# Two-layer graph autoencoder with residual, then top-2 mixture-of-experts feed-forward

A Trainium2 kernel in Tile, and a series of changes to it. Each change is traced through the code, then its result is given.

`sorted_path` computes the whole result with fixed edge windows and bounded expert lists, and leaves in `flag` whether something was missed; only then does `tc.If(missed == 1)` run `general_path`, which computes the result again and stores it into `out`. For the graph, the Vector engine builds one-hot rows and the Tensor engine counts edges and applies two propagation layers in PSUM. For the experts, Pool and the Tensor engine sort the 1024 token entries into eleven lists: one of 128 slots for each of eight experts, and three shared ones for the overflow. `deliver` adds the weighted rows to `out` with accumulating indirect DMAs from the Pool queue; an unfilled slot is aimed at a row from `TOK` on, in one of `ASIDE` = 5 blocks of 128 rows. Tile derives waits from the recorded accesses, and `deliver` treats each pair of deliveries by hand with `order` or `tc.declare_no_dep`.

## The inputs

The reference program's inputs, by name, type and shape:

~~~text
x: float32 [1250, 512]
src: int32 [41250]
dst: int32 [41250]
L0_gnn_W1: float32 [128, 512]
L0_gnn_b1: float32 [128]
L0_gnn_W2: float32 [64, 128]
L0_gnn_b2: float32 [64]
L0_gnn_Wd1: float32 [128, 64]
L0_gnn_bd1: float32 [128]
L0_gnn_Wd2: float32 [256, 128]
L0_gnn_bd2: float32 [256]
L0_gnn_Wd3: float32 [512, 256]
L0_gnn_bd3: float32 [512]
L0_ffn_expert_weights: float32 [512, 2]
L0_ffn_expert_indices: int32 [512, 2]
L0_ffn_w1: float32 [8, 512, 256]
L0_ffn_w2: float32 [8, 256, 512]
~~~

## The kernel

This version passes the check below. Parts that the changes do not touch are left out, as marked.

~~~python
from contextlib import ExitStack
import concourse.bass as bass
import concourse.tile as tile
from concourse import mybir
from concourse.masks import make_identity
from concourse._compat import with_exitstack
F32 = mybir.dt.float32
F16 = mybir.dt.float16
BF16 = mybir.dt.bfloat16
U16 = mybir.dt.uint16
I32 = mybir.dt.int32
AF = mybir.ActivationFunctionType
OP = mybir.AluOpType
P = 128
LN_EPS = 1e-5
def kernel_body(tc, *args):
    nc = tc.nc
    with tc.tile_pool(name="flag", bufs=1) as pool:
        flag = pool.tile([1, 1], I32, name="flag")
        earlier = sorted_path(tc, flag, *args)
        missed = nc.values_load(flag[0:1, 0:1], min_val=0, max_val=1)
        with tc.If(missed == 1):
            general_path(tc, earlier, *args)
GN = 6
SL = 256
WIN = 896
GB = 8
SG = 16
LATE = 2
TW = 16
CAP = 160
SHARED = ((0, 1, 2, 3), (4, 5, 6), (7,))
LAYER = (4, 8, 10, 12)
@with_exitstack
def sorted_path(
    ctx: ExitStack,
    tc: tile.TileContext,
    flag: bass.AP,
    x: bass.AP,
    src: bass.AP,
# ... lines 41 to 56 left out
):
    nc = tc.nc
    N, D = x.shape
    E = src.shape[0]
    HID = W1T.shape[1]
    LAT = W2T.shape[1]
    D1 = Wd1T.shape[1]
    D2 = Wd2T.shape[1]
    NT = (N + P - 1) // P
    KD = D // P
    K2 = D2 // P
    TOK, TOPK = ew.shape
    TT = TOK // P
    NE, _, FF = w1.shape
    KF = FF // P
    assert HID == P and D1 == P and D == 512 and TOK == 512 and 2 * LAT == P
    NG = (N + GN - 1) // GN
    LASTG = (NG - 1) // SG * SG
    CG = (NG + 1) // 2
    NK = GN * NT
    HT = SL // P
    assert HT == 2 and CG <= P and NT <= TW and GB * NK <= 512
    assert LATE * NT % 4 == 0 and NK % 4 == 0
    def rows(t):
        return min(P, N - t * P)
    NF = N // P
    chunks = [(c, min(512, N - c)) for c in range(0, N, 512)]
    WAHEAD = 3
    MORE = 2
    REST = CAP - P
    ST = NE + len(SHARED)
# ... lines 88 to 91 left out
    const = ctx.enter_context(tc.tile_pool(name="const", bufs=1))
    big = ctx.enter_context(tc.tile_pool(name="big", bufs=1))
    wring = ctx.enter_context(tc.tile_pool(name="wring", bufs=WAHEAD))
    work = ctx.enter_context(tc.tile_pool(name="work", bufs=2))
    dram = ctx.enter_context(tc.tile_pool(name="dram", bufs=1, space=bass.MemoryType.DRAM))
    held = ctx.enter_context(tc.tile_pool(name="held", bufs=len(chunks), space=bass.MemoryType.PSUM))
    graph_only = ctx.enter_context(ExitStack())
    graph = graph_only.enter_context(tc.tile_pool(name="graph", bufs=1))
    ohp = graph_only.enter_context(tc.tile_pool(name="ohp", bufs=3))
    accs = graph_only.enter_context(tc.tile_pool(name="accs", bufs=2, space=bass.MemoryType.PSUM))
    mixed = graph_only.enter_context(tc.tile_pool(name="mixed", bufs=3, space=bass.MemoryType.PSUM))
    def held_bank(name):
        return held.tile([P, 512], F32, tag="held", name=name)
    def bank(name):
        return mixed.tile([P, 512], F32, tag="mixed", name=name)
# ... lines 107 to 109 left out
    win = graph.tile([CG, 2, WIN], I32)
# ... lines 111 to 129 left out
    xs = big.tile([P, NT, D], F32)
    W1s = const.tile([P, KD, HID], F32)
    SOON = 5
    def load_x(t, q):
        q.dma_start(out=xs[: rows(t), t, :], in_=x[t * P : t * P + rows(t)])
# ... lines 135 to 138 left out
    ews = const.tile([P, TT, TOPK], F32)
    eis = const.tile([P, TT, TOPK], I32)
    nc.sync.dma_start(out=eis, in_=ei.rearrange("(t p) k -> p t k", p=P))
    nc.sync.dma_start(out=ews, in_=ew.rearrange("(t p) k -> p t k", p=P))
    gi = const.tile([CG, 2], F32)
# ... lines 144 to 146 left out
    iota_m = const.tile([P, P], F16)
# ... lines 148 to 150 left out
    iota_n = const.tile([P, GN, NT], F16)
# ... lines 152 to 159 left out
    ident = const.tile([P, P], F32)
    make_identity(nc, ident)
    node0 = const.tile([CG, 2], F32)
    nc.vector.tensor_scalar(node0, gi, float(GN), None, op0=OP.mult)
    first = const.tile([CG, 2], F32)
    nc.vector.tensor_scalar(first, gi, float(slope), float(half), op0=OP.mult, op1=OP.subtract)
    nc.vector.tensor_scalar(first, first, 0.0, float(last), op0=OP.max, op1=OP.min)
    lead = const.tile([CG, 2, 2], F32)
    nc.vector.tensor_scalar(lead[:, 0, :], gi, -float(GN), None, op0=OP.mult)
    nc.vector.tensor_scalar(lead[:, 1, :], gi, -float(GN * TW), None, op0=OP.mult)
    ones16 = const.tile([P, 1], F16)
    nc.vector.memset(ones16, 1.0)
    ones = const.tile([P, 1], F32)
    nc.vector.memset(ones, 1.0)
    eps = const.tile([P, 1], F32)
    nc.vector.memset(eps, LN_EPS)
    warm = const.tile([P, 1], F32)
    nc.scalar.activation(warm, eps, AF.Sqrt)
    ident16 = const.tile([P, P], F16)
    nc.vector.tensor_copy(ident16, ident)
    identb = const.tile([P, P], BF16)
    nc.vector.tensor_copy(identb, ident)
    mv = const.tile([P, NT, 2], F32)
    deg = const.tile([P, NT], F32)
    root = const.tile([P, NT], F32)
    dcol = const.tile([P, NT], F32)
    hs = graph.tile([P, NT, HID], F32)
    h2 = graph.tile([P, NT, LAT], F32)
# ... lines 188 to 195 left out
    lates = [graph.tile([P, SG, NK], F16, name=f"on1_{i}") for i in range(3)]
    for late in lates:
        nc.vector.memset(late, 0.0)
    iota_d = graph.tile([P, 2, HT * CG, GN], F16)
# ... lines 200 to 205 left out
    less = const.tile([CG, 2], F32)
    begin = const.tile([CG, 2], I32)
    sg = graph.tile([CG, 2, SL], I32)
    dg = graph.tile([CG, 2, SL], I32)
    winh = win.bitcast(U16).rearrange("p c (w two) -> p c w two", two=2)
    for c in range(2):
        junk = graph.tile([CG, WIN], F16, tag="junk", name=f"junk{c}")
# ... lines 213 to 236 left out
    PER = 512 // HID
    products = [held_bank(f"ph{j}") for j in range((NT + PER - 1) // PER)]
    def statistics(t):
        r = rows(t)
        st = work.tile([P, 6], F32, tag="st", name=f"st{t}")
        nc.vector.bn_stats(st[:r], xs[:r, t, :])
        nc.vector.bn_aggr(mv[:r, t, :], st[:r])
    xTs = {}
    centered = {}
    def center(t):
        r = rows(t)
        centered[t] = work.tile([P, D], F32, tag="xc", name=f"xc{t}")
        nc.scalar.activation(
            centered[t][:r], xs[:r, t, :], AF.Identity, bias=mv[:r, t, 0:1], scale=-1.0
        )
    def turned(t):
        r = rows(t)
        if t not in centered:
            center(t)
        xc = centered.pop(t)
        pt = bank(f"pt{t}").rearrange("p (k r) -> p k r", k=KD)
        for k in range(KD):
            nc.tensor.transpose(pt[:, k, :r], xc[:r, k * P : (k + 1) * P], ident[:r, :r])
        xTs[t] = work.tile([P, KD, P], F32, tag="xT", name=f"xT{t}")
        nc.scalar.copy(xTs[t][:, :, :r], pt[:, :, :r])
    def product(t):
        r = rows(t)
        xT = xTs.pop(t)
        to = products[t // PER][:r, (t % PER) * HID : (t % PER + 1) * HID]
        for k in range(KD):
            nc.tensor.matmul(to, xT[:, k, :r], W1s[:, k, :], start=(k == 0), stop=(k == KD - 1))
    keys_m = graph.tile([P, 2 * CG, HT, 4], F16)
    keys_n = graph.tile([P, 2 * CG, HT, 4], F16)
    keys_d = graph.tile([P, 2, HT * CG, 2], F16)
    def keys(c):
        def new(dt, name):
            return graph.tile([CG, SL], dt, tag=name, name=f"{name}{c}")
# ... lines 274 to 283 left out
    def more_keys(c, key_d, scaled):
        def new(dt, name):
            return graph.tile([CG, SL], dt, tag=name, name=f"{name}{c}")
# ... lines 287 to 316 left out
    line = dram.tile([NT * P], F32, name="line")
    drow = big.tile([P, N], F32)
    rrow = win.rearrange("p c w -> p (c w)").bitcast(F32)[0:1, :N]
    ohd = graph.tile([P, HT, 2 * CG, GN], F16)
    def degree_rows(c):
        nc.vector.tensor_tensor(
            ohd[:, :, c * CG : (c + 1) * CG].rearrange("p h g (a f) -> p h g a f", f=2),
            iota_d[:, c].rearrange("p (h g) (a f) -> p h g a f", h=HT, f=2),
            keys_d[:, c]
            .rearrange("p (h g) f -> p h g f", h=HT)
            .unsqueeze(3)
            .broadcast_to([P, HT, CG, GN // 2, 2]),
            op=OP.is_equal,
        )
# ... lines 331 to 347 left out
    def degree_row():
        for c, w in chunks:
            pr = bank(f"pr{c}")
            for h in range(HT):
                nc.tensor.matmul(
                    pr[0:1, :w], ones16, nodes[:, h, c : c + w], start=(h == 0), stop=(h == HT - 1)
                )
            nc.scalar.activation(rrow[:, c : c + w], pr[0:1, :w], AF.Sqrt, bias=ones[0:1])
    def degree_inverse():
        nc.vector.reciprocal(dcol, root)
        nc.vector.tensor_mul(dcol2, dcol, dcol)
        nc.sync.dma_start(out=line.rearrange("(t p) -> p t", p=P), in_=dcol)
        nc.sync.dma_start(
            out=drow, in_=bass.AP(tensor=line.tensor, offset=line.offset, ap=[[0, P], [1, N]])
        )
    cuts = []
    slot = [0]
    def cut(h, parts, name):
        r, n = h.shape[0], h.free_size()
        low = work.tile([P, 512], F32, tag="low32", name=f"low{name}")[:r, :n]
        low = low.rearrange("p (a b) -> p a b", b=h.shape[2])
        nc.scalar.copy(parts[0], h)
        def middle():
            nc.vector.tensor_sub(low, h, parts[0])
            nc.scalar.copy(parts[1], low)
            cuts.append((slot[0], lambda: nc.vector.tensor_sub(parts[2], low, parts[1])))
        cuts.append((slot[0], middle))
    def cut_on():
        ready = [c for c in cuts if c[0] < slot[0]][:2]
        for c in ready:
            cuts.remove(c)
            c[1]()
        slot[0] += 1
    hp = [graph.tile([P, NT, HID], BF16, name=f"hp{i}") for i in range(3)]
    scale = const.tile([P, NT], F32)
    dcol2 = const.tile([P, NT], F32)
    sd = const.tile([P, NT], F32)
    def deviations(a, b):
        nc.scalar.activation(sd[:, a:b], mv[:, a:b, 1], AF.Sqrt, bias=eps)
    def scales(a, b):
        nc.vector.reciprocal(scale[:, a:b], sd[:, a:b])
        nc.vector.scalar_tensor_tensor(
            scale[:, a:b], scale[:, a:b], -1.0, dcol[:, a:b], op0=OP.mult, op1=OP.mult
        )
# ... lines 392 to 402 left out
    T = big.tile([P, NT, NG * GN], BF16)
    supers = [(g, min(SG, NG - g)) for g in range(0, NG, SG)]
    def onehot(to, iota, key):
        n = iota.shape[1]
        j = key.shape[1]
        nc.vector.tensor_tensor(
            to.rearrange("p j (a f) -> p j a f", f=4),
            iota.rearrange("p (a f) -> p a f", f=4).unsqueeze(1).broadcast_to([P, j, n // 4, 4]),
            key.unsqueeze(2).broadcast_to([P, j, n // 4, 4]),
            op=OP.is_equal,
        )
    def source_rows(g0, ng):
        om = ohp.tile([P, SG * HT, P], F16, tag="om", name=f"om{g0}")
        km = keys_m.rearrange("p g h f -> p (g h) f")
        onehot(om[:, : ng * HT], iota_m, km[:, g0 * HT : (g0 + ng) * HT])
        return om
    def target_rows(g0, ng):
        on0 = ohp.tile([P, SG, NK], F16, tag="on0", name=f"on0_{g0}")
        onehot(on0[:, :ng], iota_n, keys_n[:, g0 : g0 + ng, 0, :])
        on1 = lates[g0 // SG % len(lates)]
        n0 = LATE * NT if g0 < LASTG else 0
        onehot(on1[:, :ng, n0:], iota_n[:, n0:], keys_n[:, g0 : g0 + ng, 1, :])
        return on0, on1
    def count(g0, ng, oh, at):
        om, on0, on1 = oh
        acc = accs.tile([P, 512], F32, tag="acc", name=f"acc{g0}")
# ... lines 429 to 445 left out
    def fill(n):
        for _ in range(min(n, len(pieces))):
            pieces.pop(0)()
    h1T = graph.tile([P, N], F32)
    h2hm = big.tile([P, NT, 2 * LAT], BF16)
    h2lo = big.tile([P, NT, LAT], BF16)
    def spread(ps, c, w, t, stationaries, start, stop, row0=0):
        r = rows(t)
        lo, hi = max(c, t * P), min(c + w, t * P + r)
        whole = [(s, m, T[:r, t, c : c + w], 0, w) for s, m in stationaries]
        loops = []
        if hi > lo:
            loop = identb[:r, lo - t * P : hi - t * P]
            loops = [(s, m, loop, lo - c, hi - c) for s, m in stationaries]
        order = whole + loops if start else loops + whole[::-1]
        for i, (s, m, moving, a, b) in enumerate(order):
            nc.tensor.matmul(
                ps[row0 : row0 + m, a:b],
                s[:r, t, :m],
                moving,
                start=start and i == 0,
                stop=stop and i == len(order) - 1,
            )
    def first_layer(c, w):
        box = {}
        def part(t):
            if t == 0:
                box["ps"] = bank(f"l1_{c}")
                nc.tensor.matmul(
                    box["ps"][:, :w], b1r, rrow[:, c : c + w], start=True, stop=False
                )
            spread(box["ps"], c, w, t, [(q, HID) for q in hp], False, t == NT - 1)
        def finish():
            nc.scalar.activation(h1T[:, c : c + w], box["ps"][:, :w], AF.Relu)
        def second():
            p2 = bank(f"p2_{c}")
            ts = range(c // P, NT if c + w == N else (c + w) // P)
            for t in ts:
                r = rows(t)
                j = (t - ts[0]) * LAT
                nc.tensor.matmul(
                    p2[:r, j : j + LAT], h1T[:, t * P : t * P + r], W2s, start=True, stop=True
                )
            for t in ts:
                r = rows(t)
                j = (t - ts[0]) * LAT
                nc.scalar.mul(h2[:r, t, :], p2[:r, j : j + LAT], dcol2[:r, t : t + 1])
            s = slice(ts[0], ts[-1] + 1)
            cut(h2[:, s, :], [h2hm[:, s, :LAT], h2hm[:, s, LAT:], h2lo[:, s, :]], f"g{c}")
        pieces.extend([lambda t=t: part(t) for t in range(NT)])
        pieces.append(finish)
        pieces.append(second)
    sums = {}
    def second_parts(c, w, ts, thick):
        def part(t):
            if t == 0 and thick:
                sums[c] = held_bank(f"l2_{c}")
            pair = (h2hm, 2 * LAT) if thick else (h2lo, LAT)
            row0 = 0 if thick else t % 2 * LAT
            spread(sums[c], c, w, t, [pair], t == 0 and thick, t == NT - 1 and thick, row0)
        return [lambda t=t: part(t) for t in ts]
    Wd2s = const.tile([P, D2], F32)
    Wd3s = const.tile([P, K2, D], F32)
    bd3s = const.tile([P, D], F32)
    first_w, second_w = {}, {}
    def ring_of(e):
        return wring if e % (WAHEAD + MORE) < WAHEAD else wpost
    def load_first(e):
        if e < NE:
            first_w[e] = ring_of(e).tile([P, KD, FF], F32, tag="w1", name=f"w1_{e}")
            nc.sync.dma_start(out=first_w[e], in_=w1[e].rearrange("(k p) f -> p k f", p=P))
    def load_second(e):
        if e < NE:
            second_w[e] = ring_of(e).tile([P, KF, D], F32, tag="w2", name=f"w2_{e}")
            nc.sync.dma_start(out=second_w[e], in_=w2[e].rearrange("(k p) f -> p k f", p=P))
    def load_expert(e):
        load_first(e)
        load_second(e)
# ... lines 524 to 542 left out
    W2s = const.tile([P, LAT], F32)
    nc.sync.dma_start(out=W2s, in_=W2T)
    Wd1s = const.tile([P, D1], F32)
    for k in range(2):
        nc.sync.dma_start(out=Wd1s[k * LAT : (k + 1) * LAT, :], in_=Wd1T)
    def column(a, n, name):
        t = const.tile([n, 1], F32, name=name)
        nc.sync.dma_start(out=t, in_=a.rearrange("(p o) -> p o", o=1))
        return t
    b1r = const.tile([1, HID], F32)
# ... lines 553 to 561 left out
    def weights():
        for e in range(WAHEAD):
            load_expert(e)
    bias1 = const.tile([P, 1], F32)
    def latent_bias():
        pb = bank("pb")
        nc.tensor.matmul(pb[:, 0:1], Wd1s[:LAT], b2s, start=True, stop=True)
        nc.scalar.activation(bias1, pb[:, 0:1], AF.Identity, bias=bd1s)
# ... lines 570 to 572 left out
    )
    deliveries = [("LH".index(x[0]), int(x[1:])) for x in steps.split() if x[0] in "LH"]
    ASIDE = 5
    assert TOK + ASIDE * P <= N
    BL = TT * TOPK
    oh = const.tile([P, BL, NE], F16)
    upto = const.tile([P, BL + 1, NE], F16)
    tri = const.tile([P, P], F16)
    every = const.tile([P, P], F16)
    ids = const.tile([P, BL], F32)
    info = const.tile([P, BL, 5], BF16)
    ranks = const.tile([P, BL, NE], F32)
    refused = const.tile([P, BL + TT], F32)
    at_row = graph.tile([P, BL, P], BF16)
    parts = const.tile([P, BL, 5, ST], BF16)
    lists = const.tile([P, 5, TOPK, ST], F32)
    row = const.tile([P, 1], F32)
    aside = const.tile([P, TOPK, ST], F32)
    tokens = const.tile([P, ST], I32)
    targets = const.tile([P, TOPK, ST], I32)
    wslot = const.tile([P, TOPK, ST], F32)
    pool = nc.gpsimd
    def router_pairs():
# ... lines 596 to 607 left out
        pool.iota(
            row, pattern=[[0, 1]], base=0, channel_multiplier=1, allow_small_or_imprecise_dtypes=True
        )
        pool.memset(aside, 0.0)
        for i, (k, j) in enumerate(deliveries):
            if i % ASIDE:
                pool.memset(aside[:, k, j : j + 1], float(i % ASIDE * P))
        pool.tensor_add(aside, aside, row.unsqueeze(2).broadcast_to([P, TOPK, ST]))
        e = const.tile([P, TT, TOPK], F32, name="e")
        diff = const.tile([P, TT], F32, name="diff")
        share = const.tile([P, TT, TOPK], F32, name="share")
        a = const.tile([P, TT], F32, name="wa")
        b = const.tile([P, TT], F32, name="wb")
        pool.tensor_copy(e, eis)
        pool.tensor_sub(diff, e[:, :, 0], e[:, :, 1])
        pair = ids.rearrange("p (t k) -> p t k", k=TOPK)
        pool.tensor_single_scalar(a, diff, 0.0, op=OP.max)
        pool.tensor_sub(pair[:, :, 0], e[:, :, 0], a)
        pool.tensor_add(pair[:, :, 1], e[:, :, 1], a)
        def chosen(to, w, op):
            pool.tensor_single_scalar(to, diff, 0.0, op=op)
            pool.tensor_mul(to, to, w)
        for k in range(TOPK):
            chosen(a, ews[:, :, k], OP.is_lt)
            chosen(b, ews[:, :, 1 - k], OP.is_gt)
            pool.tensor_add(share[:, :, k], a, b)
        total = const.tile([P, TT], F32, name="total")
        twice = const.tile([P, TOPK, TT], F32, name="twice")
        pool.tensor_add(total, ews[:, :, 0], ews[:, :, 1])
        pool.tensor_single_scalar(a, diff, 0.0, op=OP.is_equal)
        pool.tensor_single_scalar(b, e[:, :, 0], float(NE - 1), op=OP.is_equal)
        pool.tensor_mul(twice[:, 1, :], a, b)
        pool.tensor_sub(twice[:, 0, :], a, twice[:, 1, :])
        for k in range(TOPK):
            pool.tensor_mul(a, twice[:, k, :], total)
            pool.tensor_add(share[:, :, k], share[:, :, k], a)
            pool.tensor_single_scalar(a, twice[:, 1 - k, :], -float(2 * NE), op=OP.mult)
            pool.tensor_add(pair[:, :, k], pair[:, :, k], a)
        for b in range(BL):
            pool.tensor_scalar(
                oh[:, b, :], iota_m[:, :NE], ids[:, b : b + 1], None, op0=OP.is_equal
            )
        run = oh
        for i, step in enumerate((1, 2, 4)):
            to = upto[:, 1:] if step == 4 else const.tile([P, BL, NE], F16, name=f"run{i}")
            pool.tensor_copy(to[:, :step], run[:, :step])
            pool.tensor_add(to[:, step:], run[:, step:], run[:, : BL - step])
            run = to
        base = const.tile([P, BL], F32, name="base")
# ... lines 657 to 670 left out
    def router_ranks():
        pr = bank("pr")[:, : BL * NE]
        nc.tensor.matmul(
            pr, every, upto[:, :BL].rearrange("p b e -> p (b e)"), start=True, stop=False
        )
        nc.tensor.matmul(pr, tri, oh.rearrange("p b e -> p (b e)"), start=False, stop=True)
        nc.scalar.copy(ranks, pr.rearrange("p (b e) -> p b e", e=NE))
    def router_places():
# ... lines 679 to 684 left out
        def new(name):
            return const.tile([P, BL], F32, name=name)
        beyond, batch, chunk, at = new("beyond"), new("batch"), new("chunk"), new("at")
        pool.tensor_single_scalar(beyond, rank, float(P), op=OP.is_ge)
        pool.tensor_single_scalar(chunk, ids, -1.0, op=OP.mult)
        pool.tensor_scalar(at, ids, float(REST), -float(P), op0=OP.mult, op1=OP.add)
        for b in range(1, len(SHARED)):
            e0 = SHARED[b][0]
            pool.tensor_single_scalar(batch, ids, float(e0), op=OP.is_ge)
            pool.tensor_add(chunk, chunk, batch)
            pool.tensor_single_scalar(
                batch, batch, float(REST * (SHARED[b - 1][0] - e0)), op=OP.mult
            )
            pool.tensor_add(at, at, batch)
        pool.tensor_single_scalar(chunk, chunk, float(NE), op=OP.add)
        pool.tensor_mul(chunk, chunk, beyond)
        pool.tensor_add(chunk, chunk, ids)
        pool.tensor_mul(at, at, beyond)
        pool.tensor_add(at, at, rank)
        pool.tensor_single_scalar(refused[:, :BL], rank, float(CAP), op=OP.is_ge)
        chunks_of = chunk.rearrange("p (t k) -> p t k", k=TOPK)
        pool.tensor_sub(refused[:, BL:], chunks_of[:, :, 0], chunks_of[:, :, 1])
        pool.tensor_single_scalar(refused[:, BL:], refused[:, BL:], 0.0, op=OP.is_equal)
        none = new("none")
        pool.tensor_single_scalar(none, refused[:, :BL], float(ST), op=OP.mult)
        pool.tensor_add(chunk, chunk, none)
        pool.tensor_single_scalar(none[:, :TT], refused[:, BL:], float(2 * ST), op=OP.mult)
        pool.tensor_add(chunks_of[:, :, 1], chunks_of[:, :, 1], none[:, :TT])
        in_chunk = const.tile([P, BL, ST], BF16, name="in_chunk")
        for b in range(BL):
            pool.tensor_scalar(
                at_row[:, b, :], iota_m, at[:, b : b + 1], None, op0=OP.is_equal
            )
            pool.tensor_scalar(
                in_chunk[:, b, :], iota_m[:, :ST], chunk[:, b : b + 1], None, op0=OP.is_equal
            )
        pool.tensor_tensor(
            parts,
            in_chunk.unsqueeze(2).broadcast_to([P, BL, 5, ST]),
            info.unsqueeze(3).broadcast_to([P, BL, 5, ST]),
            op=OP.mult,
        )
    def router_lists():
        pl = bank("pl")
        n = 5 * ST
        for k in range(TOPK):
            for t in range(TT):
                b = t * TOPK + k
                nc.tensor.matmul(
                    pl[:, k * n : (k + 1) * n],
                    at_row[:, b, :],
                    parts[:, b].rearrange("p c j -> p (c j)"),
                    start=(t == 0),
                    stop=(t == TT - 1),
                )
        nc.scalar.copy(
            lists, pl[:, : TOPK * n].rearrange("p (k c j) -> p c k j", k=TOPK, j=ST)
        )
    def router_tokens():
        token, other = lists[:, 0], lists[:, 1]
        pool.tensor_add(token, token, other)
        pool.tensor_single_scalar(token, token, float(TOK), op=OP.add)
        pool.tensor_add(other[:, 0], token[:, 0], token[:, 1])
        pool.tensor_scalar(other[:, 0], other[:, 0], -float(TOK), 0.0, op0=OP.add, op1=OP.max)
        pool.tensor_single_scalar(other[:, 0], other[:, 0], float(TOK), op=OP.min)
        pool.tensor_copy(tokens, other[:, 0])
        pool.tensor_single_scalar(other, token, float(TOK), op=OP.is_equal)
        pool.tensor_mul(other, other, aside)
        pool.tensor_add(other, other, token)
        pool.tensor_copy(targets, other)
        pool.tensor_add(wslot, lists[:, 4], lists[:, 3])
        pool.tensor_add(wslot, wslot, lists[:, 2])
    def both(f, *ts):
        return [lambda t=t: f(t) for t in ts]
    SPLIT = PER * (NT // PER)
    plan = {
# ... lines 761 to 779 left out
    done = 0
    for k, (g0, ng) in enumerate(supers):
        om, on0, on1 = made.pop(k)
        for at in range(0, SG, GB):
            if k + 1 < len(supers):
                if at == 0:
                    ahead = (source_rows(*supers[k + 1]),)
                else:
                    made[k + 1] = (*ahead, *target_rows(*supers[k + 1]))
            if at < ng:
# ... lines 790 to 802 left out
    def add_last_bias(t):
        r = rows(t)
        nc.vector.tensor_add(xs[:r, t, :], xs[:r, t, :], bd3s[:r])
# ... lines 806 to 811 left out
    last = pieces.pop()
    def thick(c, ts):
        return second_parts(*c, ts, thick=True)
    def thin(c, ts):
        return second_parts(*c, ts, thick=False)
    pieces.extend(thick(c0, range(half)) + thin(c0, range(half)))
# ... lines 818 to 828 left out
    XG = 5
    YB = 7
    post = ctx.enter_context(tc.tile_pool(name="post", bufs=1, reuse_waits="tile"))
    rings = ctx.enter_context(tc.tile_pool(name="rings", bufs=XG, reuse_waits="tile"))
    ybufs = ctx.enter_context(tc.tile_pool(name="ybufs", bufs=YB, reuse_waits="tile"))
    wpost = ctx.enter_context(tc.tile_pool(name="wpost", bufs=MORE, reuse_waits="tile"))
    psum = ctx.enter_context(
        tc.tile_pool(name="psum", bufs=5, space=bass.MemoryType.PSUM, reuse_waits="tile")
    )
    def bank(name):
        return psum.tile([P, 512], F32, tag="ps", name=name)
    z, y1, y2 = {}, {}, {}
    def latent(c, w):
        z[c] = work.tile([P, 512], F32, tag="z", name=f"z{c}")
        nc.vector.tensor_mul(z[c][:, :w], sums[c][:, :w], drow[:, c : c + w])
    def decode1(c, w):
        p1 = bank(f"pd1_{c}")
        nc.tensor.matmul(p1[:, :w], Wd1s, z[c][:, :w], start=True, stop=True)
        y1[c] = work.tile([P, 512], F32, tag="y1", name=f"y1_{c}")
        nc.scalar.activation(y1[c][:, :w], p1[:, :w], AF.Relu, bias=bias1)
    def decode2(c, w):
        y2[c] = post.tile([P, K2, 512], F32, tag=f"y2_{c}", name=f"y2_{c}")
        for k in range(K2):
            p2 = bank(f"pd2_{c}_{k}")
            nc.tensor.matmul(
                p2[:, :w], Wd2s[:, k * P : (k + 1) * P], y1[c][:, :w], start=True, stop=True
            )
            nc.scalar.activation(y2[c][:, k, :w], p2[:, :w], AF.Relu, bias=bd2s[k])
# ... lines 857 to 869 left out
    x2 = post.tile([P, TT, D], F32)
    mv2 = post.tile([P, TT, 2], F32)
    sd2 = post.tile([P, TT], F32)
    rs2 = post.tile([P, TT], F32)
    x2d = dram.tile([TOK + 1, D], F32, name="x2d")
    zeros = post.tile([1, D], F32)
# ... lines 876 to 878 left out
    def second_stats(t):
        st = work.tile([P, 6], F32, tag="st", name=f"st2_{t}")
        nc.vector.bn_stats(st, xs[:, t, :])
        nc.vector.bn_aggr(mv2[:, t, :], st)
        nc.scalar.activation(sd2[:, t : t + 1], mv2[:, t, 1:2], AF.Sqrt, bias=eps)
    def second_norm(t):
        nc.vector.reciprocal(rs2[:, t : t + 1], sd2[:, t : t + 1])
        nc.vector.tensor_scalar(
            x2[:, t, :],
            xs[:, t, :],
            mv2[:, t, 0:1],
            rs2[:, t : t + 1],
            op0=OP.subtract,
            op1=OP.mult,
        )
        nc.sync.dma_start(out=x2d[t * P : (t + 1) * P, :], in_=x2[:, t, :])
    def fetch(j):
        xg[j] = rings.tile([P, D], F32, tag="xg", name=f"xg{j}")
        pool.indirect_dma_start(
            out=xg[j],
            out_offset=None,
            in_=x2d[:],
            in_offset=bass.IndirectOffsetOnAxis(ap=tokens[:, j : j + 1], axis=0),
        )
    xgT = post.tile([P, KD, NE, CAP], F32)
    turns = [0]
    def second_turn(j):
# ... lines 906 to 910 left out
        else:
            es = SHARED[j - NE]
            to = xgT[:, :, es[0] : es[0] + len(es), P:]
            pt = pt[:, :, : len(es) * REST].rearrange("p k (e r) -> p k e r", r=REST)
        (nc.scalar.copy if turns[0] % 2 else nc.vector.tensor_copy)(to, pt)
        turns[0] += 1
    hT = {}
    def hidden(e):
        hT[e] = post.tile([P, KF, CAP], F32, tag=f"hT{e % 5}", name=f"hT{e}")
        ph = held_bank(f"eh{e}")[:, : KF * CAP].rearrange("p (f s) -> p f s", f=KF)
        for f in range(KF):
            for k in range(KD):
                nc.tensor.matmul(
                    ph[:, f, :],
                    first_w[e][:, k, f * P : (f + 1) * P],
                    xgT[:, k, e, :],
                    start=(k == 0),
                    stop=(k == KD - 1),
                )
        nc.scalar.activation(hT[e], ph, AF.Gelu)
    def results(j):
        es = (j,) if j < NE else SHARED[j - NE]
        py = bank(f"ey{j}")
        for f in range(KF):
            for i, e in enumerate(es):
                a, b, to = (0, P, py) if j < NE else (P, CAP, py[i * REST : (i + 1) * REST])
                nc.tensor.matmul(
                    to, hT[e][:, f, a:b], second_w[e][:, f, :], start=(f == 0), stop=(f == KF - 1)
                )
        n = P if j < NE else len(es) * REST
        kinds = [k for k in range(TOPK) if es != ((NE - 1,), (0,))[k]]
        y = {}
        for k in kinds:
            y[k] = ybufs.tile([P, D], F32, tag="y", name=f"y{j}_{k}")
            if k:
                nc.vector.tensor_scalar(
                    y[k][:n], py[:n], wslot[:n, k, j : j + 1], None, op0=OP.mult
                )
            else:
                nc.scalar.mul(y[k][:n], py[:n], wslot[:n, k, j : j + 1])
        ready[j] = (es, n, y)
    ready = {}
    delivered = []
    between = post.tile([1, 1], F32)
    def deliver(k, j):
        es, n, y = ready[j]
        pool.memset(between, 0.0)
        ins = pool.indirect_dma_start(
            out=out[:, :],
            out_offset=bass.IndirectOffsetOnAxis(ap=targets[:n, k, j : j + 1], axis=0),
            in_=y[k][:n],
            in_offset=None,
            compute_op=OP.add,
        ).ins
        for i, (k0, j0, es0, ins0) in enumerate(delivered):
            low, high = (es, es0) if k < k0 else (es0, es)
            if (k != k0 and j != j0 and low[0] < high[-1]) or len(delivered) - i >= ASIDE:
                order(ins, ins0)
            else:
                tc.declare_no_dep(ins, ins0, reason="rows of different tokens")
        assert deliveries[len(delivered)] == (k, j)
        delivered.append((k, j, es, ins))
    def order(ins, ins0):
        tc.add_manual_dep(
            ins,
            ins0.name,
            mybir.DependencyInfo(mybir.DependencyClass.Sync, mybir.DependencyReason.DATA),
            reason="rows of a token in both",
        )
    for e in range(WAHEAD, WAHEAD + MORE):
# ... lines 981 to 992 left out
    decode2(*c0)
    fill(len(pieces))
    latent(*c2)
    gelu = const.tile([P, 1], F32, name="gelu")
# ... lines 997 to 1003 left out
    second_norm(TT - 1)
    queue = [j for b, es in enumerate(SHARED) for j in (es[0], NE + b, *es[1:])]
    fetched, made_up = list(queue), list(queue)
    for _ in range(XG):
        fetch(fetched.pop(0))
# ... lines 1009 to 1012 left out
    for t in range(TT, NT):
        decode3(c1[0] if t < 2 * TT else c2[0], t)
    def turn_next(e):
        need = {e, NE + share_of[e]}
        while need & set(made_up):
            j = made_up.pop(0)
            second_turn(j)
            if fetched:
                fetch(fetched.pop(0))
    turn_next(0)
    covered = const.tile([P, 1], F32, name="covered")
    over = const.tile([P, 1], F32, name="over")
    nc.vector.tensor_reduce(covered, deg, mybir.AxisListType.X, OP.add)
    nc.vector.tensor_reduce(over, refused, mybir.AxisListType.X, OP.add)
    nc.vector.tensor_sub(covered, covered, over)
    turn_next(1)
    hidden(0)
    pc = bank("pc")
    nc.tensor.matmul(pc[0:1, 0:1], covered, ones, start=True, stop=True)
    nc.vector.tensor_scalar(flag, pc[0:1, 0:1], float(E), None, op0=OP.not_equal)
    def first(e):
        if e + 1 < NE:
            turn_next(e + 1)
        if e:
            hidden(e)
            load_first(e + WAHEAD + MORE)
    load_first(WAHEAD + MORE)
    for step in steps.split():
        what, j = step[0], int(step[1:])
        if what == "f":
            first(j)
        elif what == "s":
            results(j)
            if j == NE:
                for e in range(WAHEAD + MORE, NE):
                    load_second(e)
        else:
            deliver("LH".index(what), j)
    return [ins for _, _, _, ins in delivered]
@with_exitstack
def general_path(
    ctx: ExitStack,
    tc: tile.TileContext,
    earlier: list,
    x: bass.AP,
    src: bass.AP,
    dst: bass.AP,
# ... lines 1060 to 1073 left out
    out: bass.AP,
):
    nc = tc.nc
    def store(out, in_):
        ins = nc.sync.dma_start(out=out, in_=in_).ins
        for ins0 in earlier:
            tc.add_manual_dep(
                ins,
                ins0.name,
                mybir.DependencyInfo(mybir.DependencyClass.Sync, mybir.DependencyReason.DATA),
                reason="rows of the output",
            )
    N, D = x.shape
    E = src.shape[0]
    HID = W1T.shape[1]
    LAT = W2T.shape[1]
    D1 = Wd1T.shape[1]
    D2 = Wd2T.shape[1]
    NT = (N + P - 1) // P
    NPAD = NT * P
    KD = D // P
    K2 = D2 // P
    TOK, TOPK = ew.shape
    TT = TOK // P
    NE, _, FF = w1.shape
    KF = FF // P
    assert HID == P and D1 == P and D == 512 and TOK == 512
    def rows(t):
        return min(P, N - t * P)
    chunks = [(c, min(512, N - c)) for c in range(0, N, 512)]
    NB = 3
    WB = (N + NB - 1) // NB
    blocks = [(b * WB, min(WB, N - b * WB)) for b in range(NB)]
    WAHEAD = 3
    const = ctx.enter_context(tc.tile_pool(name="gconst", bufs=1))
    big = ctx.enter_context(tc.tile_pool(name="gbig", bufs=1))
    wring = ctx.enter_context(tc.tile_pool(name="gwring", bufs=WAHEAD))
    ohp = ctx.enter_context(tc.tile_pool(name="gohp", bufs=2))
    work = ctx.enter_context(tc.tile_pool(name="gwork", bufs=2))
    psum = ctx.enter_context(tc.tile_pool(name="gpsum", bufs=8, space=bass.MemoryType.PSUM))
    def bank(name):
        return psum.tile([P, 512], F32, tag="ps", name=name)
    EC = (E + P - 1) // P
# ... lines 1117 to 1119 left out
    edges_i = const.tile([P, 2, EC], I32)
    nc.vector.memset(edges_i, -1)
    for k, (a, q) in enumerate(((src, nc.sync), (dst, nc.scalar))):
        for lo, hi in ((0, even), (even, full)):
            if hi > lo:
# ... lines 1125 to 1133 left out
    iota = const.tile([P, NPAD], F16)
# ... lines 1135 to 1137 left out
    ident = const.tile([P, P], F32)
    make_identity(nc, ident)
    ones = const.tile([P, P], F32)
    nc.vector.memset(ones, 1.0)
    eps = const.tile([P, 1], F32)
    nc.vector.memset(eps, LN_EPS)
    edges = const.tile([P, 2, EC], F32)
    nc.vector.tensor_copy(edges, edges_i)
    xs = big.tile([P, NT, D], F32)
    NF = N // P
# ... lines 1148 to 1150 left out
    W1s = const.tile([P, KD, HID], F32)
    nc.scalar.dma_start(out=W1s, in_=W1T.rearrange("(k p) f -> p k f", p=P))
    W2s = const.tile([P, LAT], F32)
    nc.scalar.dma_start(out=W2s, in_=W2T)
    Wd1s = const.tile([LAT, D1], F32)
    nc.scalar.dma_start(out=Wd1s, in_=Wd1T)
    Wd2s = const.tile([P, D2], F32)
    nc.scalar.dma_start(out=Wd2s, in_=Wd2T)
    Wd3s = const.tile([P, K2, D], F32)
    nc.scalar.dma_start(out=Wd3s, in_=Wd3T.rearrange("(k p) f -> p k f", p=P))
    def column(a, n, name):
        t = const.tile([n, 1], F32, name=name)
        nc.scalar.dma_start(out=t, in_=a.rearrange("(p o) -> p o", o=1))
        return t
# ... lines 1165 to 1168 left out
    bd3s = const.tile([P, D], F32)
# ... lines 1170 to 1172 left out
    ews = const.tile([P, TT, TOPK], F32)
    nc.scalar.dma_start(out=ews, in_=ew.rearrange("(t p) k -> p t k", p=P))
    eis = const.tile([P, TT, TOPK], I32)
    nc.scalar.dma_start(out=eis, in_=ei.rearrange("(t p) k -> p t k", p=P))
    expert_w = {}
    def load_expert(e):
        if e < NE:
            a = wring.tile([P, KD, FF], F32, tag="w1", name=f"w1_{e}")
            nc.sync.dma_start(out=a, in_=w1[e].rearrange("(k p) f -> p k f", p=P))
            b = wring.tile([P, KF, D], F32, tag="w2", name=f"w2_{e}")
            nc.sync.dma_start(out=b, in_=w2[e].rearrange("(k p) f -> p k f", p=P))
            expert_w[e] = (a, b)
    for e in range(WAHEAD):
        load_expert(e)
    def normalised(t, r, name):
        st = work.tile([P, 6], F32, tag="st", name=f"{name}st{t}")
        nc.vector.bn_stats(st[:r], xs[:r, t, :])
        mv = work.tile([P, 2], F32, tag="mv", name=f"{name}mv{t}")
        nc.vector.bn_aggr(mv[:r], st[:r])
        sd = work.tile([P, 1], F32, tag="sd", name=f"{name}sd{t}")
        nc.scalar.activation(sd[:r], mv[:r, 1:2], AF.Sqrt, bias=eps[:r])
        rs = work.tile([P, 1], F32, tag="rs", name=f"{name}rs{t}")
        nc.vector.reciprocal(rs[:r], sd[:r])
        xn = work.tile([P, D], F32, tag="xn", name=f"{name}xn{t}")
# ... lines 1197 to 1200 left out
    def transposed(xn, r, to, name):
        pt = bank(name).rearrange("p (k r) -> p k r", k=KD)
        for k in range(KD):
            nc.tensor.transpose(pt[:, k, :r], xn[:r, k * P : (k + 1) * P], ident[:r, :r])
        nc.scalar.copy(to, pt[:, :, :r])
    hs = big.tile([P, NT, HID], F32)
    def first_product(t):
        r = rows(t)
        xn = normalised(t, r, "a")
        xT = work.tile([P, KD, P], F32, tag="xT", name=f"xT{t}")
# ... lines 1211 to 1220 left out
    T = big.tile([P, NT, N], F32)
    nc.vector.memset(T, 0.0)
    with tc.For_i(0, EC, 1) as j:
        ohs = ohp.tile([P, NPAD], F16, name="ohs")
        nc.vector.tensor_scalar(ohs, iota, edges[:, 0, bass.ds(j, 1)], None, op0=OP.is_equal)
        ohd = ohp.tile([P, NPAD], F16, name="ohd")
# ... lines 1227 to 1234 left out
    degp = big.tile([P, NPAD], F32)
# ... lines 1236 to 1244 left out
    def inverse_root(to, ps, name):
        n = to.shape[1]
        sq = work.tile([P, 512], F32, tag="sq", name=name)
        nc.scalar.activation(sq[:, :n], ps[:, :n], AF.Sqrt)
        nc.vector.reciprocal(to, sq[:, :n])
    dcol = const.tile([P, NT], F32)
# ... lines 1251 to 1256 left out
    drow = big.tile([P, N], F32)
# ... lines 1258 to 1261 left out
    def spread(h, m, c, w, name):
        ps = bank(name)
        for t in range(NT):
            r = rows(t)
            nc.tensor.matmul(
                ps[:m, :w], h[:r, t, :m], T[:r, t, c : c + w], start=(t == 0), stop=(t == NT - 1)
            )
        u = work.tile([P, 512], F32, tag="u", name=f"u{name}")
        nc.vector.tensor_mul(u[:m, :w], ps[:m, :w], drow[:m, c : c + w])
        return u
# ... lines 1272 to 1274 left out
    h1T = big.tile([P, N], F32)
    h2 = big.tile([P, NT, LAT], F32)
# ... lines 1277 to 1288 left out
    eif = const.tile([P, TT * TOPK], F32)
    nc.vector.tensor_copy(eif, eis.rearrange("p t k -> p (t k)"))
    cw = const.tile([P, NE, TT], F32)
    for e in range(NE):
        m = work.tile([P, TT, TOPK], F32, tag="cm", name=f"cm{e}")
        nc.vector.scalar_tensor_tensor(
            m.rearrange("p t k -> p (t k)"),
            eif,
            float(e),
            ews.rearrange("p t k -> p (t k)"),
            op0=OP.is_equal,
            op1=OP.mult,
        )
        nc.vector.tensor_reduce(cw[:, e, :], m, mybir.AxisListType.X, OP.add)
    def decode(c, w):
        u = spread(h2, LAT, c, w, f"l2_{c}")
        zT = work.tile([LAT, 512], F32, tag="zT", name=f"zT{c}")
        nc.scalar.activation(zT[:, :w], u[:LAT, :w], AF.Identity, bias=b2s)
        p1 = bank(f"pd1_{c}")
        nc.tensor.matmul(p1[:, :w], Wd1s, zT[:, :w], start=True, stop=True)
        y1 = work.tile([P, 512], F32, tag="y1", name=f"y1_{c}")
        nc.scalar.activation(y1[:, :w], p1[:, :w], AF.Relu, bias=bd1s)
        y2 = work.tile([P, K2, 512], F32, tag="y2", name=f"y2_{c}")
        for k in range(K2):
            p2 = bank(f"pd2_{c}_{k}")
            nc.tensor.matmul(
                p2[:, :w], Wd2s[:, k * P : (k + 1) * P], y1[:, :w], start=True, stop=True
            )
            nc.scalar.activation(y2[:, k, :w], p2[:, :w], AF.Relu, bias=bd2s[k])
        for t in range(c // P, (c + w + P - 1) // P):
            r = rows(t)
            p3 = bank(f"pd3_{t}")
            for k in range(K2):
                nc.tensor.matmul(
                    p3[:r],
                    y2[:, k, t * P - c : t * P - c + r],
                    Wd3s[:, k, :],
                    start=(k == 0),
                    stop=(k == K2 - 1),
                )
            nc.vector.tensor_add(xs[:r, t, :], p3[:r], xs[:r, t, :])
            if t >= TT:
                store(out[t * P : t * P + r, :], xs[:r, t, :])
    x2T = big.tile([P, KD, TOK], F32)
    def second_norm():
        for t in range(TT):
            xn = normalised(t, P, "b")
            transposed(xn, P, x2T[:, :, t * P : (t + 1) * P], f"qt{t}")
    def expert(e):
        hT = work.tile([P, KF, TOK], F32, tag="hT", name=f"hT{e}")
        for f in range(KF):
# ... lines 1340 to 1348 left out
            nc.scalar.activation(hT[:, f, :], ph, AF.Gelu)
        return hT
    def combine(e, hT):
        for t in range(TT):
# ... lines 1353 to 1361 left out
            nc.vector.scalar_tensor_tensor(
                xs[:, t, :], py, cw[:, e, t : t + 1], xs[:, t, :], op0=OP.mult, op1=OP.add
            )
            if e == NE - 1:
                store(out[t * P : (t + 1) * P, :], xs[:, t, :])
    decode(*chunks[0])
    second_norm()
    for c, w in chunks[1:]:
        decode(c, w)
    hT = expert(0)
    for e in range(NE):
        ahead = expert(e + 1) if e + 1 < NE else None
        combine(e, hT)
        load_expert(e + WAHEAD)
        hT = ahead
_TRANSPOSED = {"L0_gnn_W1", "L0_gnn_W2", "L0_gnn_Wd1", "L0_gnn_Wd2", "L0_gnn_Wd3"}
_INS = [
# ... lines 1379 to 1383 left out
def kernel(**inputs):
    import numpy as _np
    import concourse.bacc as _bacc
    import concourse.tile as _tile
    from concourse import mybir as _mybir
    from concourse.bass_utils import run_bass_kernel_spmd as _run
    nc = _bacc.Bacc("TRN2", target_bir_lowering=False, num_devices=1)
    arrays, args = {}, []
    for name in _INS:
        a = _np.asarray(inputs[name])
        a = _np.ascontiguousarray(a.T if name in _TRANSPOSED else a)
        arrays[f"in_{name}_dram"] = a
        args.append(
            nc.dram_tensor(f"in_{name}_dram", a.shape, _mybir.dt.from_np(a.dtype), kind="ExternalInput").ap()
        )
    shape = _np.shape(inputs["x"])
    args.append(nc.dram_tensor("out_dram", shape, _mybir.dt.float32, kind="ExternalOutput").ap())
    with _tile.TileContext(nc) as tc:
        kernel_body(tc, *args)
    r = _run(nc, [arrays], core_ids=[0])
    return r.results[0]["out_dram"]
~~~

## The check

Each version is built for the chip and then run in the instruction-level simulator with its race detector on. The run must end, and the outputs must be finite and agree with the reference within bounds. A version can fail by a data race (a PSUM bank conflict among them), a semaphore race, a deadlock, NaN or inf, wrong values, a read of memory that it has not written, or a refusal by the build. The simulator fills memory that was never written with NaN and refuses most reads of bytes that still belong to an earlier tile. Tile gives a tile its slot at its first write; tiles of one tag take their slots in the order in which the code first writes them, while other ready work may be reordered; a deadlock over slots is found when the kernel is built.

## Change 1, to the kernel above

~~~diff
--- before.py
+++ after.py
@@ -962,9 +962,9 @@
             in_offset=None,
             compute_op=OP.add,
         ).ins
-        for i, (k0, j0, es0, ins0) in enumerate(delivered):
+        for k0, j0, es0, ins0 in delivered:
             low, high = (es, es0) if k < k0 else (es0, es)
-            if (k != k0 and j != j0 and low[0] < high[-1]) or len(delivered) - i >= ASIDE:
+            if k != k0 and j != j0 and low[0] < high[-1]:
                 order(ins, ins0)
             else:
                 tc.declare_no_dep(ins, ins0, reason="rows of different tokens")
~~~

The change drops the clause that orders a delivery after those issued `ASIDE` or more places earlier, so only the test on `k`, `j` and the expert ranges calls `order`. Two things are to be checked: whether deliveries that carry rows of one token are still ordered, and whether any two deliveries whose unfilled slots share rows of `out` through `aside` are kept apart.

`router_pairs` puts a token's lower expert a under `k = 0` and its higher expert b under `k = 1`. Two deliveries carrying one token then have `low[0] <= a < b <= high[-1]`. A token whose two entries fall in one chunk has the second moved out of range by `2 * ST`, so `j` differs as well. The remaining test orders these pairs.

Slot p, when unfilled in delivery i, is aimed at row `TOK` + (i % 5) * 128 + p, so blocks repeat every five deliveries. `results` makes 9 tiles for `k = 0` and 10 for `k = 1`, with 1120 + 1152 = 2272 slots. At most 1024 are filled, so at least 1248 aim at 640 rows.

Pairs of one `k` now reach `tc.declare_no_dep`; so do `H3` and `L9`, where `low` is `(4, 5, 6)`, `high` is `(3,)` and 4 < 3 is false. A block is used again without a wait. The Trainium skill, "DMA: Bandwidth & Descriptors", states that nothing holds the bytes between an accumulate's read and its write. `wslot` is zero there, so a lost addition would change no value, but the additions into `out` race.

Verdict: it fails with a data race.

Result: the version failed with a data race.

~~~text
RaceCondition: Single-core race (core 0)
READ(out_dram) without proper synchronization with prior op WRITE(out_dram) that updates DMASW6_49 to 48, but this READ only waited on DMASW6_49 >= 32. Both are SDMA packets (numbered per (queue, engine) ring, over the whole run, in the order their producers registered them): prior is packet #22 on SWDGE queue 0 (qPoolDynamic) engine 0; current is packet #27 on SWDGE queue 0 (qPoolDynamic) engine 0: same ring (engine 0), but no packet from #22 up to (not including) #27 carries DMB, and a bit on the later packet itself orders nothing before it. Remedy: DMB on the earlier packet (or one between  [cut]
[cut]
~~~

## Change 2, to the kernel above

~~~diff
--- before.py
+++ after.py
@@ -1328,7 +1328,7 @@
                 )
             nc.vector.tensor_add(xs[:r, t, :], p3[:r], xs[:r, t, :])
             if t >= TT:
-                store(out[t * P : t * P + r, :], xs[:r, t, :])
+                nc.sync.dma_start(out=out[t * P : t * P + r, :], in_=xs[:r, t, :])
     x2T = big.tile([P, KD, TOK], F32)
     def second_norm():
         for t in range(TT):
~~~

The change makes the store in `decode` of `general_path`, for tiles from `TT` on, a plain `nc.sync.dma_start`, while `combine` keeps `store`. Two things are to be checked: whether the stores in `combine` still wait for every delivery in `earlier`, and whether the plain stores wait for every delivery that can add to rows of `out` from `TOK` on through `targets`.

`sorted_path` returns `[ins for _, _, _, ins in delivered]`, one instruction per delivery. `combine` calls `store` for tiles 0 to 3 when `e == NE - 1`, and `store` adds one `DependencyClass.Sync` dependency for each `ins0` in `earlier`. These four stores wait for every delivery, as the list and the loop are untouched.

The plain stores in `decode` start at `t` = 4, row 512. Deliveries do reach these rows: an unfilled slot p is aimed at `TOK` + (i % 5) * 128 + p, which is 512 to 1151, inside `out` by `assert TOK + ASIDE * P <= N`. Tiles 4 to 8 are thus shared, and an order is needed.

A part of it comes from the destination `out[:, :]` of the deliveries. The rows are known only at run time, so Tile records a write of the whole tensor, and a later `nc.sync.dma_start` into any rows gets a write-after-write edge to the last delivery. `tc.declare_no_dep(ins, ins0, ...)` cancels edges between two deliveries only.

Verdict: it passes the check.

Result: the version passed the check.

## Change 3, to the kernel above

~~~diff
--- before.py
+++ after.py
@@ -749,7 +749,7 @@
         pool.tensor_single_scalar(other[:, 0], other[:, 0], float(TOK), op=OP.min)
         pool.tensor_copy(tokens, other[:, 0])
         pool.tensor_single_scalar(other, token, float(TOK), op=OP.is_equal)
-        pool.tensor_mul(other, other, aside)
+        pool.tensor_mul(other, other, row.unsqueeze(2).broadcast_to([P, TOPK, ST]))
         pool.tensor_add(other, other, token)
         pool.tensor_copy(targets, other)
         pool.tensor_add(wslot, lists[:, 4], lists[:, 3])
~~~

The change multiplies the mask of unfilled slots in `router_tokens` by a broadcast of `row` instead of by `aside`, so their entries in `targets` come from the partition number alone. Two things are to be checked: whether the broadcast of `row` matches the shape of `other` and keeps `targets` inside `out`, and whether deliveries that `deliver` declares independent name different rows of `out`.

`other` is `lists[:, 1]`, of shape `[P, TOPK, ST]`. `row.unsqueeze(2).broadcast_to([P, TOPK, ST])` has the same shape and appears already in `router_pairs`. An unfilled slot p now gets `TOK` + p, 512 to 639, and `assert TOK + ASIDE * P <= N` puts 1151 inside `out`. Shape and range hold.

The block offset of `aside` is gone, so every delivery aims its unfilled slots at the same 128 rows. `results` makes 19 tiles with 1120 + 1152 = 2272 slots, of which at most 1024 are filled; at least 1248 entries on 128 rows is an average of 9.75 deliveries a row or more. Closer than `ASIDE` = 5 places, `deliver` orders a pair only if `k` and `j` both differ. Of any three deliveries in a row two have one `k`. `L1` and `H1` have one `j`, and a slot of expert 1 that no entry fills is unfilled in both.

Such pairs reach `tc.declare_no_dep` and add to one row of `out`. By the Trainium skill, "DMA: Bandwidth & Descriptors", sharing the Pool queue does not order them. `wslot` is zero there, so a lost addition would change no value, but the accesses race.

Verdict: it fails with a data race.

Result: the version failed with a data race.

~~~text
RaceCondition: Single-core race (core 0)
READ(out_dram) without proper synchronization with prior op WRITE(out_dram) that updates DMASW7_49 to 32, but this READ only waited on DMASW7_49 >= 16. Both are SDMA packets (numbered per (queue, engine) ring, over the whole run, in the order their producers registered them): prior is packet #15 on SWDGE queue 0 (qPoolDynamic) engine 10; current is packet #16 on SWDGE queue 0 (qPoolDynamic) engine 10: same ring (engine 10), but no packet from #15 up to (not including) #16 carries DMB, and a bit on the later packet itself orders nothing before it. Remedy: DMB on the earlier packet (or one betwe [cut]
[cut]
~~~
